# A change to a kernel

A Trainium2 kernel in raw Bass. Each change is traced through the code before it is run; then its result is given, and at the end why.

## The inputs

From the reference program:

~~~python
kernel_name = 'mk_sandwich_d1_jaxref_r4_f09347'
_drawn_inputs = setup_inputs
def setup_inputs(seed: int=0):
    np.random.seed(seed)
    _w = jnp.asarray
    def _L0_attn_setup():
        import jax, jax.numpy as jnp
        import numpy as np
        B, L, D, H = (4, 1024, 512, 16)
        HD = D // H
        EPS = 1e-09
        def phi(x):
            return jax.nn.elu(x) + 1.0
        key = jax.random.key(seed)
        k1, k2, k3 = jax.random.split(key, 3)
        x = jax.random.normal(k1, (B, L, D), dtype=jnp.float32)
        W_qkv = jax.random.normal(k2, (3 * D, D), dtype=jnp.float32) * D ** (-0.5)
        W_out = jax.random.normal(k3, (D, D), dtype=jnp.float32) * D ** (-0.5)
        return {'x': x, 'W_qkv': W_qkv, 'W_out': W_out}
    _L0_attn_in = _L0_attn_setup()
    def _L0_ffn_setup():
        import jax, jax.numpy as jnp
        import numpy as np
        GROUP_SIZE = 64
        def ternary_quant(w_fp32, g=GROUP_SIZE):
            w = w_fp32.astype(jnp.bfloat16)
            w_g = w.reshape(-1, g)
            scale = jnp.clip(jnp.mean(jnp.abs(w_g), axis=-1, keepdims=True), 1e-08, None)
            q = jnp.clip(jnp.round(w_g / scale), -1, 1)
            w_hat = (q * scale).reshape(w.shape)
            return w + jax.lax.stop_gradient(w_hat - w)
        def rms_norm(x):
            eps = jnp.finfo(x.dtype).eps.astype(jnp.float32)
            xf = x.astype(jnp.float32)
            inv = jax.lax.rsqrt(jnp.mean(xf * xf, axis=-1, keepdims=True) + eps)
            return (xf * inv).astype(x.dtype)
        key = jax.random.key(seed)
        k1, k2, k3 = jax.random.split(key, 3)
        B, S, D = (2, 512, 512)
        H = 4 * D
        x = jax.random.normal(k1, (B, S, D), dtype=jnp.float32).astype(jnp.bfloat16)
        w_gate_up = jax.random.normal(k2, (2 * H, D), dtype=jnp.float32) * 0.02
        w_proj = jax.random.normal(k3, (D, H), dtype=jnp.float32) * 0.02
        return {'x': x, 'w_gate_up': w_gate_up, 'w_proj': w_proj}
    _L0_ffn_in = _L0_ffn_setup()
    _d = {'L0_attn_x': _L0_attn_in['x'], 'L0_attn_W_qkv': _L0_attn_in['W_qkv'], 'L0_attn_W_out': _L0_attn_in['W_out'], 'L0_ffn_w_gate_up': _L0_ffn_in['w_gate_up'], 'L0_ffn_w_proj': _L0_ffn_in['w_proj']}
    _x0 = _d['L0_attn_x']
    _d['L0_attn_x'] = jax.random.normal(jax.random.fold_in(jax.random.key(seed), 1), (4, 1024, 512), dtype=_x0.dtype)
    del _x0
    return _d
def setup_inputs(seed=0):
    import zlib
    import numpy as np
    out = dict(_drawn_inputs(seed))
    spreads = {}
    factors = {}
    for name, (base, spread) in spreads.items():
        noise = np.random.default_rng([zlib.crc32(name.encode()), seed]).standard_normal(out[name].shape)
        drawn = base * np.exp(spread * noise) if base else spread * noise
        out[name] = jnp.asarray(drawn.astype(out[name].dtype))
    for name, factor in factors.items():
        out[name] = (out[name] * factor).astype(out[name].dtype)
    return out
~~~

## The kernel

This version passes the check below. Parts that the changes do not touch are left out, as marked.

~~~python
from contextlib import ExitStack
import concourse.bass as bass
from concourse import mybir
F32 = mybir.dt.float32
F32R = mybir.dt.float32r
BF16 = mybir.dt.bfloat16
FP16 = mybir.dt.float16
ALU = mybir.AluOpType
ACT = mybir.ActivationFunctionType
AX_X = mybir.AxisListType.X
P = 128
EPS_LN = 1e-5
# ... lines 13 to 21 left out
def sandwich_kernel(nc, x_in, w_qkv, w_out, w_gu, w_proj, out):
    B, L, D = x_in.shape
# ... lines 24 to 39 left out
    with ctx:
# ... lines 41 to 88 left out
        x1_b = sb("x1_b", [P, NT, D], F32, at_sets + 4 * NT * D)
# ... lines 90 to 139 left out
        TURNED = {0: [2], 1: [3], 2: [4], 3: [5]}
        for m in range(4, MT):
            n = TURNED[m - 1][-1] + 1
            TURNED[m] = [n, n + 1] if m % 2 == 0 else [n]
        assert TURNED[MT - 1] == [NBATCH - 1]
        QW = 2 * N
        QG = QW // GROUP
        RAW = 3
        PARTS = 1
        RING = 6
        raw_q = sb("raw_q", [P, RAW, N], F32)
# ... lines 151 to 160 left out
        raw_q_in = [sem(f"raw_q_in{i}") for i in range(RAW)]
# ... lines 162 to 251 left out
                    yield r, bank, wqkv_hi, wqkv_lo, slice((part * KD + j) * P, (part * KD + j + 1) * P)
                else:
                    yield r, bank, wout_hi, wout_lo, slice((r - NG) * P, (r - NG + 1) * P)
        def half_source(b, i):
            kind, n = BATCHES[b]
            if kind == "gu":
                return w_gu[i * FF + n * P:i * FF + (n + 1) * P, :]
            return w_proj.rearrange("(r p) k -> p r k", p=P)[:, :, (2 * n + i) * P:(2 * n + i + 1) * P]
        def half_place(b, i):
            kind, n = BATCHES[b]
            if kind == "gu":
                return wgu_t[:, :, i * FF + n * P:i * FF + (n + 1) * P]
            return wproj_t[:, 2 * n + i].rearrange("p (r e) -> p r e", e=P)
        def own_instruction(eng):
            eng.sem_inc(passed_pool if eng is nc.gpsimd else passed_dve, 1)
        class Step:
            def __init__(self, which):
                self.odd = which % 2 == 1
                self.att = which < NC
                self.next = which < NC - 1
                self.early = which == NC - 1
                self.last = which == NC
                self.single = E_OUT if self.early else MT
        def run_steps(eng, step):
            for s in range(3, NC + 1):
                step(s, Step(s))
        block = ctx.enter_context(nc.Block())
        @block.sync
        def _(sp):
            def load_raw(i):
                if i < KD:
                    rows = w_qkv.rearrange("(s j p) k -> p j s k", s=3, p=P)[:, i]
                else:
                    rows = w_out.rearrange("(t p) k -> p t k", p=P)
                sp.dma_start(raw_a[i][:], rows).then_inc(raw_a_in[i], 16)
            def load_halves(first, last):
                for n in range(first, last):
                    if n >= RAW:
                        sp.wait_ge(q_wb, n - RAW + 1)
                    src = half_source(n // 2, n % 2)
                    dst = raw_q[:, n % RAW]
                    if len(src.shape) == 3:
                        dst = dst.rearrange("p (r e) -> p r e", e=P)
                    sp.dma_start(dst, src).then_inc(raw_q_in[n % RAW], 16)
            for t in range(NT):
                sp.dma_start(xn[:, t], x_ch[0][:, t]).then_inc(x0_in[t], 16)
            for i in range(KD + 1):
                load_raw(i)
            load_halves(0, RAW)
# ... lines 301 to 311 stand in the diff
            sp.wait_ge(t3_done, 2 * KD)
            sp.dma_start(xn[:], x_ch[2]).then_inc(x_loaded, 16)
            load_halves(34, 2 * NBATCH)
            sp.wait_ge(y_ready, NT)
            sp.wait_ge(kept_x1, 16)
            sp.dma_start(x1[:], out_ch[1]).then_inc(back_x1, 16)
            sp.dma_start(out_ch[0], xn[:]).then_inc(stored, 16)
            sp.wait_ge(stored, 16)
            sp.dma_start(xn[:], x_ch[3]).then_inc(x_loaded, 16)
            def finish(s, do):
                if do.last:
                    for t in range(NT):
                        sp.wait_ge(y_ready, at(NT, s - 1, t))
                        sp.dma_start(out_ch[s - 1][:, t], x1[:, t]).then_inc(stored, 16)
                    return
                sp.wait_ge(y_ready, NT * s)
                if do.att and not do.early:
                    sp.dma_start(x1[:], x_ch[s]).then_inc(xres_loaded, 16)
                sp.dma_start(out_ch[s - 1], xn[:]).then_inc(stored, 16)
            def step(s, do):
                if do.next:
                    sp.wait_ge(t3_done, KD * s)
                    sp.dma_start(xn[:], x_ch[s + 1]).then_inc(x_loaded, 16)
                if do.early:
                    sp.wait_ge(att_hi, KD * (s + 1))
                    sp.wait_ge(att_lo, KD * (s + 1))
                    sp.dma_start(x1_last[:], x_ch[s]).then_inc(xres_loaded, 16)
                finish(s, do)
            sp.wait_ge(back_x1, 16)
            finish(2, Step(2))
            run_steps(sp, step)
            sp.wait_ge(stored, 16 * (NC - 1 + NT))
        @block.tensor
        def _(pe):
            def transpose_raw(first, last):
                for r, bank, _, _, _ in weight_tiles(first, last):
                    i, n = divmod(r, 3) if r < NG else (KD, r - NG)
                    if n == 0:
                        pe.wait_ge(raw_a_in[i], 16)
                    if r >= 8:
                        pe.wait_ge(wa_hi, r - 3)
                        pe.wait_ge(wa_lo, r - 3)
                    elif r >= 4:
                        pe.wait_ge(xt_hi, r - 3)
                        pe.wait_ge(xt_lo, r - 3)
                    for k in range(KD):
                        done = pe.transpose(bank[:, k * P:(k + 1) * P], raw_a[i][:, n, k * P:(k + 1) * P], ident_f[:])
                    done.then_inc(wa_t, 1)
            def transpose_x(c, tiles=range(KD), bank=lambda k: ps[k]):
# ... lines 361 to 592 left out
            def feed_forward_of_both():
# ... lines 594 to 598 left out
                for m in range(BEHIND):
                    first, last = TURNED[m][0], TURNED[m][-1]
# ... lines 601 to 614 left out
                for m in range(BEHIND, MT):
                    first, last = TURNED[m][0], TURNED[m][-1]
# ... lines 617 to 692 left out
        def _(act):
# ... lines 694 to 697 left out
            def cast(b):
                wb = PLACES[b][0]
                if b >= RING:
                    act.wait_ge(q_t, 2 * (b - RING + 1))
                elif b < 4:
                    act.wait_ge(qkv_done, NG)
                else:
                    act.wait_ge(out_done, NT)
                for i in range(2):
                    n = 2 * b + i
                    act.wait_ge(raw_q_in[n % RAW], 16 * (n // RAW + 1))
                    act.activation(wb[:, i * N:(i + 1) * N], raw_q[:, n % RAW], ACT.Copy).then_inc(q_wb, 1)
            def put_half(b, i):
                act.wait_ge(q_t, 2 * b + i + 1)
                src = ps[3][:].rearrange("p (k n) -> p k n", n=P)
                kind, n = BATCHES[b]
                if kind == "gu":
                    act.activation(half_place(b, i), src, ACT.Copy).then_inc(q_out, 1)
                else:
                    if n == 0 and i == 0:
                        act.wait_ge(qkv_done, 2 * NG)
                    act.wait_ge(q_grow, n + 1)
                    act.activation(half_place(b, i), src, ACT.Copy,
                                   scale=grow[:, 2 * n + i:2 * n + i + 1]).then_inc(q_out, 1)
            def turn(b):
                kind, m = BATCHES[b]
                if kind == "gu":
                    act.wait_ge(q_shrink, m // 2 + 1)
                    if m >= 2:
                        act.wait_ge(q_t, 2 * (GU_AT[m - 2] + 1))
                    act.activation(diag[:, m % 2], unit_b[:], ACT.Copy, scale=shrink[:, m:m + 1]).then_inc(q_diag, 1)
            def turn_and_cast(b):
                if b + 2 < NBATCH:
                    turn(b + 2)
                if b + RING < NBATCH:
                    cast(b + RING)
# ... lines 734 to 751 left out
            def out_hi(s, j):
                act.wait_ge(att_out, at(KD, s, j))
                if s == 2:
                    act.wait_ge(FF_SECOND["pr_done"], j + 1)
                if j == 0 and s == 3:
                    act.wait_ge(FF_SECOND["pr_done"], MT)
                if j == 0 and s > 3:
                    act.wait_ge(out_done, NT * s)
                act.activation(outt_of(s, 0)[:, j], sets_of(s)[2][:, j % 2], ACT.Copy).then_inc(att_hi, 1)
            def x3_hi(f, tiles=range(KD), first_bank=0, x=x3t):
                for i, k in enumerate(tiles):
                    act.wait_ge(t3_done, at(KD, f, k))
                    act.activation(x[:, 0, k], ps[first_bank + i][:], ACT.Copy).then_inc(x3t_hi, 1)
            def hidden_gate(s, m, single=MT):
                f = s - 1
                q, c = ffn(f)
                act.wait_ge(q["gate_done"], at(MT, c, m))
                if m < 2:
                    act.wait_ge(q["acc_done"], (MT - 1) * c)
                elif m == 2:
                    act.wait_ge(q["sq_done"], at(MT, c, 0))
                else:
                    act.wait_ge(q["acc_done"], (MT - 1) * c + m - 2)
                if f == 1 and m == 0:
                    act.wait_ge(out_done, 2 * NT)
                act.activation(ht_of(f)[:, m % 2], pair_bank(f, m, 0, single)[:], ACT.Silu,
                               scale=1.0 / SCALE3).then_inc(q["silu_done"], 1)
            def hidden_hi(s, m):
                f = s - 1
                q, c = ffn(f)
                act.wait_ge(q["h_done"], at(MT, c, m))
                if f == 1:
                    if m == 0:
                        act.wait_ge(att_lo, 2 * KD)
                    if m == MT // 4:
                        act.wait_ge(kept_x1, 16)
                    if m == MT // 2:
                        act.wait_ge(FF_MAIN["pr_done"], EARLY)
                    if m == MT // 2 + EARLY:
                        act.wait_ge(ss_done, 1)
                    if m == 3 * MT // 4:
                        act.wait_ge(q_t, 2 * NBATCH)
                else:
                    if f == 0 and m == 0:
                        act.wait_ge(out_done, NT)
                    if f == 0 and m == EARLY:
                        act.wait_ge(out_done, 2 * NT)
                    if m == 0:
                        act.wait_ge(q["pr_done"], MT * c)
                    if m >= (HR + EARLY if f == 0 else HR):
                        act.wait_ge(q["pr_done"], at(MT, c, m - HR))
                act.activation(hid_of(f, 0, m), ht_of(f)[:, m % 2], ACT.Copy).then_inc(q["h_hi"], 1)
            def hidden_square(s, m):
                f = s - 1
                q, c = ffn(f)
                h = ht_of(f)[:, m % 2]
                act.wait_ge(q["h_lo"], at(MT, c, m))
                if m == 0 and f > 1:
                    act.wait_ge(ss_done, f)
                act.activation(acc_of(f)[:] if m == 0 else h, h, ACT.Square, scale=grow[:, m:m + 1]).then_inc(q["sq_done"], 1)
            def hidden(s, m, single=MT):
                hidden_gate(s, m, single)
                hidden_hi(s, m)
                hidden_square(s, m)
            def close(s, do):
                if do.next:
                    act.wait_ge(qkv_done, NG * (s + 1))
                    for k in range(KD):
                        act.wait_ge(t1_done, at(KD, s + 1, k))
                        act.activation(xnt[:, 0, k], ps[k][:], ACT.Copy).then_inc(xt_hi, 1)
            def step(s, do):
                if do.att:
                    features(s, 0), features(s, 1), out_hi(s, 0), features(s, 2)
                    x3_hi(s - 1)
                    out_hi(s, 1), features(s, 3)
                for m in range(MT):
                    hidden(s, m, do.single)
                    if do.early and E_OUT <= m < E_OUT + NT:
                        t = m - E_OUT
                        act.wait_ge(out_done, at(NT, s, t))
                        act.activation(o_last[:, t], ps[2 + t % 2][:], ACT.Copy).then_inc(o_kept, 1)
                    if do.early and m in (E_T3, E_T3 + 1):
                        k = 2 * (m - E_T3)
                        x3_hi(s, (k, k + 1), 2, x3t_last)
                    if m in (3, 5) and do.att:
                        out_hi(s, 1 + m // 2)
                close(s, do)
            def start():
                split_weights(0, 4)
                split_x(0)
                split_weights(4, 4 * KD)
                features(0, 0, True), features(0, 1, True), split_x(1)
                out_hi(0, 0), features(0, 2, True), out_hi(0, 1), features(0, 3, True)
                cast(0), cast(1), out_hi(0, 2), features(1, 0, True)
# ... lines 846 to 853 stand in the diff
                        put_half(b, 0)
                        if n == 0:
                            hidden_hi(1, m)
                        put_half(b, 1)
                        if m > 2:
                            turn_and_cast(b)
# ... lines 860 to 869 stand in the diff
                    hidden_gate(1, m), put_half(first, 0)
                    if n > 0:
                        hidden_square(2, n - 1)
                    hidden_hi(1, m)
                    if last > first:
                        put_half(first, 1)
                    hidden_gate(2, n), put_half(last, int(last == first)), hidden_square(1, m), hidden_hi(2, n)
                    if last > first:
                        put_half(last, 1)
                    for b in TURNED[m]:
                        turn_and_cast(b)
                for i in range(BEHIND):
                    n = MT - BEHIND + i
                    hidden_gate(2, n), hidden_square(2, n - 1)
                    if i < KD:
                        split_x(2, (i,), lambda k: ps[3])
                    hidden_hi(2, n)
                hidden_square(2, MT - 1)
                features(2, 0, True), features(2, 1, True), out_hi(2, 0), features(2, 2, True)
                out_hi(2, 1), features(2, 3, True), out_hi(2, 2), out_hi(2, 3)
                act.wait_ge(qkv_done, 3 * NG)
                split_x(3, bank=lambda k: ps[4 + k])
            start()
            run_steps(act, step)
        @block.gpsimd
        def _(pool):
            for n, (t, v) in enumerate(((ident_f, 0.0), (ident_b, 0.0), (unit_b, 0.0), (ones, 1.0), (mhalf, -0.5), (grs, GROUP * 1e-8))):
                pool.memset(t[:], v).then_inc(setup_done, 1)
            pool.wait_ge(setup_done, 6)
            for t, v in ((ident_f, 1.0), (ident_b, 1.0), (unit_b, UNIT)):
                pool.affine_select(out=t[:], in_=t[:], compare_op=ALU.not_equal, fill=v, base=0,
                                   pattern=[[-1, P]], channel_multiplier=1).then_inc(setup_done, 1)
            def part(a, i):
                return a[:, i * QW // PARTS:(i + 1) * QW // PARTS].rearrange("p (g e) -> p g e", e=GROUP)
            def spread(a, i):
                groups = a[:, i * QG // PARTS:(i + 1) * QG // PARTS]
                return groups.unsqueeze(2).to_broadcast([P, QG // PARTS, GROUP])
            def divide(b):
                wb, yq = PLACES[b]
                pool.wait_ge(q_rec, b + 1)
                for i in range(PARTS):
                    pool.tensor_tensor(part(yq, i), part(wb, i), spread(grs[:, b % RING, :, 0], i), ALU.mult).then_inc(q_y, 1)
            def row_power(i):
                pair = slice(2 * i, 2 * i + 2)
                bound, power, rest = row_bound[:, pair], grow[:, pair], shrink[:, pair]
                pool.wait_ge(q_bound, i + 1)
                pool.tensor_scalar(power, bound, LEADING_BIT, None, ALU.mult).then_inc(q_power, 1)
                pool.wait_ge(q_power, 2 * i + 1)
                pool.tensor_tensor(rest, power, bound, ALU.subtract).then_inc(q_power, 1)
                pool.wait_ge(q_power, 2 * i + 2)
                pool.tensor_tensor(power, power, rest, ALU.subtract).then_inc(q_grow, 1)
            def scale_back(b):
                yq = PLACES[b][1]
                pool.wait_ge(q_tern, b + 1)
                for i in range(PARTS):
                    pool.tensor_tensor(part(yq, i), part(yq, i), spread(gsc[:, b % RING], i), ALU.mult).then_inc(q_wh, 1)
# ... lines 926 to 949 left out
            def scale_back_and_divide(b):
                if b + 2 < NBATCH:
                    scale_back(b + 2)
                if b + 4 < NBATCH:
                    power_and_divide(b + 4)
            def power_and_divide(b):
                divide(b)
                if BATCHES[b][0] == "gu" and BATCHES[b][1] % 2 == 1:
                    row_power(BATCHES[b][1] // 2)
# ... lines 959 to 966 left out
            def norm_x1(s, x1=x1, early=False):
                f = s - 1
                rstd("3", f)
                if early:
                    pool.wait_ge(t3_done, KD * f)
                elif f < 2:
                    pool.wait_ge(t1_done, KD * 2)
                    if f == 1:
                        pool.wait_ge(t3_done, KD)
                else:
                    pool.wait_ge(t1_done, KD * (s + 1))
                    pool.wait_ge(stored, 16 * f)
                own_instruction(pool)
                for t in range(NT):
                    pool.tensor_scalar(xn[:, t], x1[:, t], LN["3"]["rstd"][:, t:t + 1], LN["3"]["nb"][:, t:t + 1],
                                       ALU.mult, ALU.add).then_inc(xn3_ready, 1)
            def add_square(f, m):
                q, c = ffn(f)
                acc = acc_of(f)
                if m >= 1:
                    pool.wait_ge(q["sq_done"], at(MT, c, m))
                    if m > 1:
                        pool.wait_ge(q["acc_done"], (MT - 1) * c + m - 1)
                    pool.tensor_tensor(acc[:], acc[:], ht_of(f)[:, m % 2], ALU.add).then_inc(q["acc_done"], 1)
            def close(s, do):
                f = s - 1
                if s > 1:
                    rstd("f", f)
                x1_of = x1_last if do.last else x1
                y = x1 if do.last else xn
                if do.next:
                    pool.wait_ge(t1_done, KD * (s + 2))
                if s == 1:
                    pool.wait_ge(t1_done, 3 * KD)
                if do.early:
                    pool.wait_ge(t3_done, KD * (s + 1))
                if do.last:
                    pool.wait_ge(y_ready, NT * f)
                for t in range(NT):
                    pool.wait_ge(fin_x, at(NT, f, t))
                    own_instruction(pool)
                    pool.tensor_scalar(y[:, t], x1_of[:, t], 1.0, LN["f"]["nb"][:, t:t + 1], ALU.mult, ALU.add).then_inc(y_ready, 1)
            def step(s, do):
                if do.att:
                    finish_x1(s - 1), numden(s, 0), norm_x1(s), numden(s, 1), numden(s, 2), numden(s, 3)
                for m in range(MT):
                    add_square(s - 1, m)
                    if m == 9 and do.next:
                        norm_x(s + 1)
                    if do.early and m == E_ADD:
                        finish_x1(s, x1_last)
                    if do.early and m == E_NORM:
                        norm_x1(s + 1, x1=x1_last, early=True)
                close(s, do)
            def start():
                norm_x(0), numden(0, 0), norm_x(1), numden(0, 1), numden(0, 2), numden(0, 3)
                numden(1, 0), divide(0), scale_back(0), numden(1, 1), rstd("2", 0), divide(1), row_power(0)
                finish_x1_rows(0), norm_x1(1), scale_back(1), divide(2)
                numden(1, 2), scale_back(2), divide(3), row_power(1)
                scale_back(3), divide(4), numden(1, 3)
# ... lines 1027 to 1041 stand in the diff
                    if TURNED[m][-1] > b:
                        scale_back_and_divide(b + 1)
                    if n > 0:
                        add_square(1, n - 1)
                    if m == MT - 1:
                        norm_x(2)
                for m in range(MT - BEHIND, MT):
                    add_square(1, m - 1)
                    if m == MT - BEHIND + 1:
                        rstd("f", 0)
                add_square(1, MT - 1)
                close(1, Step(1))
                numden(2, 0), numden(2, 1), norm_x(3), numden(2, 2), numden(2, 3)
                close(2, Step(2))
            start()
            run_steps(pool, step)
        @block.vector
        def _(dve):
            def split_weights(first, last):
                for r, bank, hi, lo, cols in weight_tiles(first, last):
                    dve.wait_ge(wa_hi, r + 1)
                    dve.tensor_tensor(lo[:, :, cols], bank[:].rearrange("p (k n) -> p k n", k=KD),
                                      hi[:].bitcast(F32)[:, :, cols], ALU.subtract).then_inc(wa_lo, 1)
            def scale(b):
                if b < NBATCH:
                    scale_sums(b), scale_rest(b)
            def scale_sums(b):
                if b < NBATCH:
                    dve.wait_ge(q_wb, 2 * (b + 1))
                    dve.tensor_reduce(grs[:, b % RING, :, 0], PLACES[b][0][:].rearrange("p (g e) -> p g e", e=GROUP), AX_X, ALU.add,
                                      apply_absolute_value=True).then_inc(q_sum, 1)
            def scale_rest(b):
                if b >= NBATCH:
                    return
                scales = gsc[:, b % RING]
                dve.wait_ge(q_sum, b + 1)
                dve.tensor_reduce(scales, grs[:, b % RING], AX_X, ALU.max).then_inc(q_scale, 1)
                dve.wait_ge(q_scale, b + 1)
                dve.reciprocal(grs[:, b % RING, :, 0], scales).then_inc(q_rec, 1)
                kind, m = BATCHES[b]
                if kind == "gu":
                    dve.tensor_reduce(row_max[:, m], scales.rearrange("p (h g) -> p h g", h=2), AX_X, ALU.max).then_inc(q_max, 1)
                    if m % 2 == 1:
                        dve.wait_ge(q_max, m + 1)
                        dve.tensor_reduce(row_bound[:, m - 1:m + 1], row_max[:, m - 1:m + 1], AX_X, ALU.mult).then_inc(q_bound, 1)
            def row_shrink(i):
                pair = slice(2 * i, 2 * i + 2)
                dve.wait_ge(q_grow, i + 1)
                dve.reciprocal(shrink[:, pair], grow[:, pair]).then_inc(q_shrink, 1)
            def shrink_turned(b):
                if b < NBATCH and BATCHES[b][0] == "gu" and BATCHES[b][1] % 2 == 1:
                    row_shrink(BATCHES[b][1] // 2)
            def ternary(b):
                if b >= NBATCH:
                    return
                y = PLACES[b][1][:]
                dve.wait_ge(q_y, PARTS * (b + 1))
                dve.tensor_scalar(y, y, 1.0 / GROUP, -1.0 / GROUP, ALU.min, ALU.max).then_inc(q_clip, 1)
                dve.wait_ge(q_clip, b + 1)
                dve.tensor_scalar(y, y, ROUND, ROUND, ALU.add, ALU.subtract).then_inc(q_tern, 1)
            def diff(b):
                if b >= NBATCH:
                    return
                wb, yq = PLACES[b]
                dve.wait_ge(q_wh, PARTS * (b + 1))
                dve.tensor_tensor(yq[:], yq[:], wb[:], ALU.subtract).then_inc(q_diff, 1)
            def stats(which, c, src, wait):
# ... lines 1109 to 1121 left out
                else:
                    eps = EPS_LN * (D // HEADS) if which == "2" else EPS_LN
                    scale = SCALE3 ** -2 if which == "3" else 1.0
                    dve.tensor_scalar(q["var"][:], q["mv"][:, :, 1], eps, scale, ALU.add, ALU.mult).then_inc(q["var_s"], 1)
# ... lines 1126 to 1132 left out
            def front(s, j, odd, start=False):
                front_features(s, j)
                front_products(s, j, start)
                front_sums(s, j, odd)
            def front_features(s, j):
                tq, tk, tr, ts = sets_of(s)
                d = j % 2
                dve.wait_ge(phi_act, at(2 * KD, s, 2 * j))
                dve.scalar_tensor_tensor(tq[:, d], tq[:, d], 1.0, tr[:, d], ALU.min, ALU.add).then_inc(phiq, 1)
                dve.wait_ge(phi_act, at(2 * KD, s, 2 * j + 1))
                dve.scalar_tensor_tensor(tk[:, d], tk[:, d], 1.0, ts[:, d], ALU.min, ALU.add).then_inc(phik, 1)
            def front_products(s, j, start=False):
                tq, tk, tr, ts = sets_of(s)
                d = j % 2
                dve.wait_ge(qkv_done, at(NG, s, 3 * j + 2))
                dve.wait_ge(phiq, at(KD, s, j))
                dve.wait_ge(phik, at(KD, s, j))
                dve.tensor_tensor(tr[:, d], tk[:, d], qkv_bank(start, 3 * j + 2)[:], ALU.mult).then_inc(kv_done, 1)
            def front_sums(s, j, odd):
                tq, tk, tr, ts = sets_of(s)
                d = j % 2
                if odd:
                    dve.wait_ge(carry_done, 2 * KD * s)
                one = ones[:, 0:1].to_broadcast([P, N])
                dve.wait_ge(phik, at(KD, s, j))
                dve.tensor_tensor_scan(ts[:, d], one, tk[:, d], carry[:, 1, j:j + 1] if odd else 0.0,
                                       ALU.mult, ALU.add).then_inc(kc_done, 1)
                dve.wait_ge(kv_done, at(KD, s, j))
                dve.tensor_tensor_scan(tr[:, d], one, tr[:, d], carry[:, 0, j:j + 1] if odd else 0.0,
                                       ALU.mult, ALU.add).then_inc(kvc_done, 1)
                dve.wait_ge(kc_done, at(KD, s, j))
                dve.tensor_copy(carry[:, 1, j:j + 1], ts[:, d, N - 1:N]).then_inc(carry_done, 1)
                dve.wait_ge(kvc_done, at(KD, s, j))
                dve.tensor_copy(carry[:, 0, j:j + 1], tr[:, d, N - 1:N]).then_inc(carry_done, 1)
            def back_reciprocal(s, j):
                tq, tk, tr, ts = sets_of(s)
                d = j % 2
                dve.wait_ge(den_ready, at(KD, s, j))
                dve.reciprocal(tk[:, d], tk[:, d]).then_inc(rec_done, 1)
            def back_output(s, j):
                tq, tk, tr, ts = sets_of(s)
                d = j % 2
                dve.wait_ge(num_ready, at(KD, s, j))
                dve.wait_ge(rec_done, at(KD, s, j))
                dve.wait_ge(carry_done, 2 * KD * s + 2 * (j + 1))
                dve.tensor_tensor(tr[:, d], tq[:, d], tk[:, d], ALU.mult).then_inc(att_out, 1)
            def back_lo(s, j):
                tq, tk, tr, ts = sets_of(s)
                d = j % 2
                dve.wait_ge(att_hi, at(KD, s, j))
                if s == 2:
                    dve.wait_ge(FF_SECOND["pr_done"], KD + j + 1)
                dve.tensor_tensor(outt_of(s, 1)[:, j], tr[:, d], outt_of(s, 0).bitcast(F32)[:, j], ALU.subtract).then_inc(att_lo, 1)
            def back_split(s, j):
                back_output(s, j)
                back_lo(s, j)
# ... lines 1189 to 1196 left out
            def stats_x1(f, x1=x1):
                stats("3", f, lambda t: x1[:, t], lambda t: dve.wait_ge(x1_ready, at(NT, f, t)))
# ... lines 1199 to 1202 left out
            def hidden(f, m, single=MT):
                hidden_value(f, m, single)
                hidden_lo(f, m)
            def hidden_value(f, m, single=MT):
                q, c = ffn(f)
                h = ht_of(f)[:, m % 2]
                dve.wait_ge(q["silu_done"], at(MT, c, m))
                dve.wait_ge(q["up_done"], at(MT, c, m))
                dve.tensor_tensor(h, h, pair_bank(f, m, 1, single)[:], ALU.mult).then_inc(q["h_done"], 1)
            def hidden_lo(f, m):
                q, c = ffn(f)
                dve.wait_ge(q["h_hi"], at(MT, c, m))
                dve.tensor_tensor(hid_of(f, 1, m), ht_of(f)[:, m % 2], hid_of(f, 0, m), ALU.subtract).then_inc(q["h_lo"], 1)
# ... lines 1216 to 1241 left out
                stats("f", f, lambda t: ps[4 + t][:], before_tile)
                add_final(f, x1_last if do.last else x1)
                if do.att and not do.early:
                    stats_att(s)
            def step(s, do):
                f = s - 1
                if do.att:
                    front_features(s, 0), add_ln2(f), front_products(s, 0), front_sums(s, 0, do.odd)
                    stats_x1(f), back_reciprocal(s, 0), back_split(s, 0)
                    front(s, 1, do.odd), back_reciprocal(s, 1)
                    x3_lo(f), back_split(s, 1), front(s, 2, do.odd)
                    hidden_value(f, 0, do.single), front_features(s, 3), hidden_lo(f, 0), front_products(s, 3)
                    hidden_value(f, 1, do.single), front_sums(s, 3, do.odd), hidden_lo(f, 1)
                for m in range(MT):
                    if not do.att or m >= 2:
                        hidden(f, m, do.single)
                    if do.early and m == E_STATS2:
                        stats("2", s, lambda t: o_last[:, t], lambda t: dve.wait_ge(o_kept, t + 1))
                    if do.early and m == E_ADD:
                        add_ln2(s, x1_last, lambda t: o_last[:, t])
                    if do.early and m == E_STATS3:
                        stats_x1(s, x1_last)
                    if do.early and m in (E_T3, E_T3 + 1):
                        k = 2 * (m - E_T3)
                        x3_lo(s, (k, k + 1), 2, x3t_last)
                    if do.att and m in (2, 4):
                        back_reciprocal(s, 1 + m // 2)
                    if do.att and m in (3, 5):
                        back_split(s, 1 + m // 2)
                    if m == 8 and do.next:
                        stats_x(s + 1)
                close(s, do)
            def tile(s, j):
                d = (s, j + 1) if j < KD - 1 else (s + 1, 0)
                back_reciprocal(s, j)
                front_features(*d), front_products(*d, True)
                back_output(s, j)
                front_sums(*d, d[0] % 2 == 1)
                back_lo(s, j)
            def start():
                stats_x(0)
                split_weights(0, 4)
                split_x(0)
                split_weights(4, 4 * KD)
                front(0, 0, False, True), stats_x(1)
                tile(0, 0), split_x(1), tile(0, 1), tile(0, 2), tile(0, 3)
                scale(0), tile(1, 0), ternary(0), scale(1)
                stats_att(0)
                add_ln2(0), row_shrink(0), stats_x1(0), diff(0)
# ... lines 1291 to 1314 stand in the diff
                    hidden_value(0, m), diff(b + 1), hidden_lo(0, m), ternary(b + 2)
                    shrink_turned(b + 3), scale(b + 4), hidden_value(1, n)
                    if TURNED[m][-1] > b:
                        diff(b + 2)
                    hidden_lo(1, n)
                    if TURNED[m][-1] > b:
                        ternary(b + 3), shrink_turned(b + 4), scale(b + 5)
                    if m == MT - 2:
                        stats_x(2)
                def before_first(t):
                    if t == 0:
                        dve.wait_ge(FF_MAIN["pr_done"], MT)
                def before_second(t):
                    if t == 0:
                        dve.wait_ge(FF_SECOND["pr_done"], MT)
                for i in range(BEHIND):
                    n = MT - BEHIND + i
                    hidden_value(1, n)
                    if i < KD:
                        split_x(2, (i,), lambda k: ps[3])
                    hidden_lo(1, n)
                    if i == 1:
                        read_square_sums(0)
                        stats("f", 0, lambda t: ps[4 + t][:], before_first)
                    if i == 2:
                        add_final(0)
                front_features(2, 0), read_square_sums(1), front_products(2, 0, True), front_sums(2, 0, False)
                tile(2, 0), stats_x(3), tile(2, 1), tile(2, 2)
                back_reciprocal(2, 3), back_output(2, 3), back_lo(2, 3)
                split_x(3, bank=lambda k: ps[4 + k])
                stats("f", 1, lambda t: ps[t][:], before_second)
                dve.wait_ge(back_x1, 16)
                add_final(1, first_bank=0)
                stats_att(2)
            start()
            run_steps(dve, step)
_INS = ['L0_attn_x', 'L0_attn_W_qkv', 'L0_attn_W_out', 'L0_ffn_w_gate_up', 'L0_ffn_w_proj']
_OUTS = [((4, 1024, 512), 'float32')]
def kernel(**inputs):
    import numpy as _np
    import concourse.bacc as _bacc
    from concourse import mybir as _mybir
    from concourse.bass_utils import run_bass_kernel_spmd as _run
    nc = _bacc.Bacc("TRN2", target_bir_lowering=False, num_devices=1, dynamic_dma_scratch_size=1024)
    arrays, args = {}, []
    for name in _INS:
        a = _np.ascontiguousarray(inputs[name])
        arrays[f"in_{name}_dram"] = a
        args.append(nc.dram_tensor(f"in_{name}_dram", a.shape, _mybir.dt.from_np(a.dtype), kind="ExternalInput").ap())
# ... lines 1364 to 1370 left out
~~~

## The check

Each version is built for the chip and then run in the instruction-level simulator with its race detector on. The run must end, and the outputs must be finite and agree with the reference within bounds. A version can fail by a data race, a semaphore race, a deadlock, NaN or inf, wrong values, a read of memory that it has not written, or a refusal by the build. The simulator fills memory that was never written with NaN and refuses most reads of bytes that still belong to an earlier tile.

## Change 1, to the kernel above

~~~diff
--- before.py
+++ after.py
@@ -301,11 +301,11 @@
             sp.wait_ge(t1_done, KD)
             sp.dma_start(xn[:], x_ch[1]).then_inc(x_loaded, 16)
             sp.dma_start(x1[:], x_ch[0]).then_inc(xres_loaded, 16)
-            load_halves(RAW, 20)
+            load_halves(RAW, 22)
             sp.wait_ge(att_hi, 2 * KD)
             sp.wait_ge(att_lo, 2 * KD)
             sp.dma_start(x1_b[:], x_ch[1]).then_inc(xres_loaded, 16)
-            load_halves(20, 30)
+            load_halves(22, 30)
             sp.wait_ge(x1_ready, 2 * NT)
             sp.dma_start(out_ch[1], x1_b[:]).then_inc(kept_x1, 16)
             load_halves(30, 34)
@@ -846,8 +846,8 @@
                 cast(2), out_hi(0, 3), features(1, 1, True)
                 cast(3), out_hi(1, 0), features(1, 2, True)
                 cast(4), turn(0), turn(1), out_hi(1, 1), put_half(0, 0), put_half(0, 1), features(1, 3, True), cast(5)
-                x3_hi(0), put_half(1, 0), hidden_gate(1, 0), put_half(1, 1), turn(2), turn(3), cast(6), cast(7)
-                hidden_hi(1, 0), put_half(2, 0), put_half(2, 1), cast(8), hidden_square(1, 0), out_hi(1, 2)
+                x3_hi(0), put_half(1, 0), hidden_gate(1, 0), put_half(1, 1), turn(2), turn(3), cast(6)
+                hidden_hi(1, 0), cast(7), put_half(2, 0), put_half(2, 1), cast(8), hidden_square(1, 0), out_hi(1, 2)
                 for m in range(1, BEHIND):
                     hidden_gate(1, m)
                     for n, b in enumerate(TURNED[m]):
@@ -860,10 +860,8 @@
                         else:
                             cast(b + RING)
                     hidden_square(1, m)
-                    if m == 1:
-                        out_hi(1, 3)
                     if m == 2:
-                        turn(5), turn(6)
+                        out_hi(1, 3), turn(5), turn(6)
                 x3_hi(1, first_bank=4, x=x3t_b)
                 for m in range(BEHIND, MT):
                     first, last, n = TURNED[m][0], TURNED[m][-1], m - BEHIND
@@ -1027,15 +1025,18 @@
                 scale_back(4), divide(5), power_and_divide(6), add_square(0, 1)
                 scale_back(5), divide(7), add_square(0, 2), scale_back(6), power_and_divide(8)
                 for m in range(3, BEHIND):
-                    if m == 5:
-                        norm_x1(2, x1_b)
-                    for b in TURNED[m]:
-                        scale_back(b + 2), power_and_divide(b + 4)
-                    add_square(0, m)
+                    b = TURNED[m][0]
+                    scale_back(b + 2)
                     if m == 3:
                         rstd("2", 1)
                     if m == 4:
                         finish_x1_rows(1, x1_b)
+                    power_and_divide(b + 4)
+                    if m == 4:
+                        norm_x1(2, x1_b)
+                    if TURNED[m][-1] > b:
+                        scale_back(b + 3), power_and_divide(b + 5)
+                    add_square(0, m)
                 for m in range(BEHIND, MT):
                     b, n = TURNED[m][0], m - BEHIND
                     scale_back_and_divide(b), add_square(0, m)
@@ -1291,24 +1292,24 @@
                 back_reciprocal(1, 1), ternary(1), scale(2), back_output(1, 1)
                 front_features(1, 2), back_lo(1, 1), front_products(1, 2, True), x3_lo(0), diff(1)
                 front_sums(1, 2, True), scale(3), ternary(2)
-                hidden_value(0, 0), diff(2), back_reciprocal(1, 2), row_shrink(1), ternary(3), hidden_lo(0, 0), scale(4)
-                front_features(1, 3), front_products(1, 3, True), back_output(1, 2), front_sums(1, 3, True), back_lo(1, 2)
-                diff(3), ternary(4), scale(5), hidden_value(0, 1), back_reciprocal(1, 3)
-                hidden_lo(0, 1), scale(6), back_split(1, 3)
-                diff(4), ternary(5), scale(7), hidden_value(0, 2), row_shrink(2), hidden_lo(0, 2)
+                hidden_value(0, 0), row_shrink(1), diff(2), ternary(3), hidden_lo(0, 0), scale(4)
+                back_reciprocal(1, 2), front_features(1, 3), front_products(1, 3, True), back_output(1, 2)
+                diff(3), ternary(4), hidden_value(0, 1), back_lo(1, 2), front_sums(1, 3, True)
+                scale(5), hidden_lo(0, 1), scale(6), diff(4), ternary(5), scale(7)
+                back_reciprocal(1, 3), hidden_value(0, 2), row_shrink(2), hidden_lo(0, 2), back_split(1, 3)
                 diff(5), ternary(6), scale(8)
                 for m in range(3, BEHIND):
                     b = TURNED[m][0]
-                    if m == 5:
-                        stats_x1(1, x1_b)
                     hidden_value(0, m), diff(b + 1), hidden_lo(0, m), ternary(b + 2)
-                    shrink_turned(b + 3), scale(b + 4)
-                    if TURNED[m][-1] > b:
-                        diff(b + 2), ternary(b + 3), shrink_turned(b + 4), scale(b + 5)
                     if m == 3:
                         stats_att(1, 4)
                     if m == 4:
                         add_ln2(1, x1_b, lambda t: ps[4 + t][:])
+                    shrink_turned(b + 3), scale(b + 4)
+                    if m == 4:
+                        stats_x1(1, x1_b)
+                    if TURNED[m][-1] > b:
+                        diff(b + 2), ternary(b + 3), shrink_turned(b + 4), scale(b + 5)
                 x3_lo(1, first_bank=4, x=x3t_b)
                 for m in range(BEHIND, MT):
                     n, b = m - BEHIND, TURNED[m][0]
~~~

### Trace

**1. The hunks.**
- SP: the split of the raw-half loads before the `x1_b` load moves from 20 to 22 (`raw_q`, `q_wb`, `raw_q_in`).
- ACT: `cast(7)` moves behind `hidden_hi(1, 0)`. `out_hi(1, 3)` moves from the end of m = 1 to the end of m = 2, before `turn(5), turn(6)`.
- Pool: inside the m loop, `rstd("2", 1)`, `finish_x1_rows(1, x1_b)` and `norm_x1(2, x1_b)` move ahead of divides. `norm_x1` goes from the start of m = 5 into m = 4.
- DVE: the tail of attention chunk 1 is re-interleaved with `scale`, `diff`, `ternary` and `hidden`. `stats_att`, `add_ln2` and `stats_x1` come earlier.

No tile, bank, shape or semaphore is new. The danger is a wait cycle or a lost order.

**2. Constants.** D = 512 gives KD = 4; L = 1024 and the four chunks of 512 rows give NT = 4. Hidden width 2048 gives MT = 16, and NG = 12. TURNED is 0:[2], 1:[3], 2:[4], 3:[5], 4:[6,7], 5:[8]. `cast(b)` produces halves 2b and 2b+1 and leaves `q_wb` at 2b+2.

**3. SP against ACT: does the later `out_hi(1, 3)` starve the loader?** At m = 2 ACT runs `cast(4 + RING)` = `cast(10)`, which waits for halves 20 and 21, and only then `out_hi(1, 3)`. SP's `sp.wait_ge(att_hi, 2 * KD)` needs 8, so with the split at 20 this would be a cycle. With 22, n = 20 needs `q_wb` >= 18 (`cast(8)` complete) and n = 21 needs 19 (first half of `cast(9)`, issued at m = 1). Both loads precede the `att_hi` wait. Then `cast(11)` wants halves 22 and 23, which come after the `x1_b` load, and by then `out_hi(1, 3)` has been issued. The cycle is avoided by exactly the right number.

**4. `cast(7)`.** Its wait is `q_t` >= 4, already met by `put_half(1, 1)`. Halves 14 and 15 need `q_wb` 12 and 13. `scale(7)` is the DVE user and comes much later. No issue.

**5. DVE, first new row.** `row_shrink(1)` needs `q_grow` 2, from Pool's `numden(1, 2), scale_back(2), divide(3), row_power(1)`. These need `front_sums(1, 2)`, `ternary(2)` and `scale(3)`, all earlier on DVE. ACT's `turn(2), turn(3)` need `q_shrink` 2 and stand before `hidden_hi(1, 0)`, for which `hidden_lo(0, 0)` waits; `row_shrink(1)` precedes that. `scale(4)` needs `q_wb` 10, before any of this.

**6. Second and third rows.** `back_reciprocal(1, 2)` needs `numden(1, 2)`, done. `back_output(1, 2)` needs carry 8 + 6 = 14, given by `front_sums(1, 2)`. `diff(3)` and `ternary(4)` need Pool's `scale_back(3), divide(4)`, which stand before `numden(1, 3)`. So Pool parks at `numden(1, 3)` until `front_sums(1, 3)`. Does anything in between need Pool further on? `hidden_value(0, 1)` waits for `hidden_gate(1, 1)`, behind `out_hi(1, 2)` (given by `back_output(1, 2)`) and `hidden_square(1, 0)` (given by `hidden_lo(0, 0)`). For m < 2 its own acc wait is zero. Then `back_lo(1, 2)` has its `att_hi`, and `front_sums(1, 3)` releases Pool. Sets of j = 2 use d = 0 and those of j = 3 use d = 1, so the swapped order of `back_lo(1, 2)` and `front_sums(1, 3)` touches different slices.

**7. Fourth row.** `scale(5)` and `scale(6)` need casts 5 and 6. `hidden_lo(0, 1)` needs ACT's `put_half(3, 0)`, whose batch has `diff(3)` and `turn(3)`. `diff(4)` follows `scale_back(4)`, and `ternary(5)` follows `divide(5)`, with `q_rec` 6 from `scale(5)`. Pool's `power_and_divide(6)` has `q_rec` 7 from `scale(6)`. `scale(7)` has `cast(7)`.

**8. Fifth row, where `back_split(1, 3)` now follows `hidden_lo(0, 2)`.** `hidden_value(0, 2)` needs `hidden_gate(1, 2)`, waiting `sq_done` 1. `hidden_lo(0, 2)` needs `put_half(4, 0)` (`diff(4)` issued) and `hidden_hi(1, 2)`. ACT then does `put_half(4, 1)`, `cast(10)` and `hidden_square(1, 2)`, and `out_hi(1, 3)` waits for `att_out` 8 from `back_output(1, 3)`. No cycle among these three queues.

Two conditions lie in unseen lines. `hidden_hi` has `if f == 0 and m == EARLY: act.wait_ge(out_done, 2 * NT)`. If EARLY were 2, `hidden_hi(1, 2)` would wait for an output projection that needs `out_hi(1, 3)`, later on the same queue. The old order, with `out_hi(1, 3)` after m = 1, shows EARLY is at least 2. The wait ladder of f = 1 (m = 8, 8 + EARLY, 12) fits 2, 3 or 4. Likewise, the place of chunk 1's projection on PE is left out: ahead of gate m = 2 it would close a cycle. Neither is settled by printed lines.

**9. `turn(5), turn(6)`.** At most `q_shrink` 3 is needed if these are gate-up rows 4 and 5. `row_shrink(2)` precedes `hidden_lo(0, 2)` and needs `row_power(2)`, reached in step 7. Order holds.

**10. Loop, m = 3 (b = 5).** `stats_att(1, 4)` now precedes `scale(9)`. It needs chunk 1's projection, whose operands are ready since `back_split(1, 3)`; `scale(9)` feeds only Pool's `power_and_divide(9)`. Pool runs `scale_back(7)` (after `ternary(7)`), `rstd("2", 1)` (after `stats_att`), then `power_and_divide(9)` (after `scale(9)`). Both queues put these in the same order.

**11. Loop, m = 4 (b = 6).** DVE: `ternary(8)`, `add_ln2`, `shrink_turned(9)`, `scale(10)`, `stats_x1`, `diff(8)`, `ternary(9)`, `scale(11)`. Pool: `scale_back(8)`, `finish_x1_rows`, `power_and_divide(10)`, `norm_x1`, `scale_back(9)`, `power_and_divide(11)`, `add_square(0, 4)`. `stats_x1` waits `x1_ready`, given by `finish_x1_rows`, ahead of which Pool needs only `add_square(0, 3)`, `ternary(8)` and `add_ln2`. `norm_x1` waits for `stats_x1`, and Pool's divide before it needs `scale(10)`, which precedes `stats_x1`. `diff(8)` needs `scale_back(8)`, done; `scale_back(9)` needs `ternary(9)`, which does not need Pool past `divide(9)`. If batch 8 is gate-up, ACT's `turn(8)` waits `q_shrink` 4, given by `shrink_turned(9)` ahead of `stats_x1`. No crossing.

**12. m = 5 and the SP tail.** Loads 22 to 29 need `q_wb` up to 27, the first half of `cast(13)`, on ACT at m = 4. SP then waits `x1_ready` 8, given at m = 4. Nothing needs half 30 earlier.

**13. Races.** `norm_x1(2, x1_b)` writes `xn` after `t1_done` 8 and `t3_done` 4, waits that travel with it. `x1_b` overlays the attention sets, but its load still waits for `att_hi` and `att_lo` 8, the last reads of the chunk's result. Ring slots of `grs` and `gsc` for batch b+6 are written only after `cast`, which is gated by `q_t`. The Trainium skill's vector engine page warns that a same-engine read-after-write needs a semaphore; `stats_x1` keeps its `x1_ready` wait after `add_ln2`.

**14. Weighing.** The printed queues contain no cycle and every moved access keeps its guard. The riskiest move is `out_hi(1, 3)` behind `cast(10)`, closed by `load_halves(RAW, 22)`. The remaining risk is deadlock through EARLY or the PE position. A pass is the forecast, with deadlock as the alternative.

Verdict before the run: it passes the check (chance of passing: 68 in 100).

### Result

The version passed the check.

## Why change 1 passed

A near version deadlocked:

~~~text
DeadlockException: Deadlock detected!
simulate(): machine quiescent with 17 timeline(s) still parked — deadlock:
  core 0 I-1007: parked on SemWait { wait: SyncWait { sync_type: semaphore, id: 174, ant_name: Some("att_hi"), wait_mode: sem_ge_imm, wait_value: Some(8), wait_reg: None }, receive_overhead_ns: 12 }
  core 0 I-10135: parked on SemWait { wait: SyncWait { sync_type: semaphore, id: 174, ant_name: Some("att_hi"), wait_mode: sem_ge_imm, wait_value: Some(8), wait_reg: None }, receive_overhead_ns: 7 }
[cut]
~~~

From that version to this one:

~~~diff
--- before.py
+++ after.py
@@ -302,9 +302,9 @@
             sp.dma_start(xn[:], x_ch[1]).then_inc(x_loaded, 16)
             sp.dma_start(x1[:], x_ch[0]).then_inc(xres_loaded, 16)
-            load_halves(RAW, 20)
+            load_halves(RAW, 22)
             sp.wait_ge(att_hi, 2 * KD)
             sp.wait_ge(att_lo, 2 * KD)
             sp.dma_start(x1_b[:], x_ch[1]).then_inc(xres_loaded, 16)
-            load_halves(20, 30)
+            load_halves(22, 30)
             sp.wait_ge(x1_ready, 2 * NT)
             sp.dma_start(out_ch[1], x1_b[:]).then_inc(kept_x1, 16)
~~~

The delicate place is `out_hi(1, 3)`, moved from the end of m = 1 to the end of m = 2 on ACT. Within m = 2, `cast(b + RING)` with b = 4 is `cast(10)`, and it waits for halves 20 and 21 before ACT can reach `out_hi(1, 3)`.

SP loads those halves. `load_halves(RAW, 22)` puts both ahead of `sp.wait_ge(att_hi, 2 * KD)`. The later one needs `q_wb` >= 21 - 3 + 1 = 19, the first half of `cast(9)`, which ACT issues at m = 1. So SP never needs `out_hi(1, 3)` in order to deliver what `cast(10)` waits for. Half 22 belongs to `cast(11)` at m = 3, behind `out_hi(1, 3)`.

The near version differs only in stopping at 20. SP then waits for `att_hi` 8 before loading half 20, while ACT waits in `cast(10)` for that half, and the eighth `att_hi` increment stands behind it. The message shows two waits parked on `att_hi` at 8, I-1007 and I-10135. One is likely the SP wait and the other likely `back_lo(1, 3)`; the message names no engine. In the kernel before the change the split at 20 was safe because `out_hi(1, 3)` preceded `cast(10)`. The rule comes from the code's in-order queues and the message.

On a chip. No chip run of this version is shown, and a pass in the simulator leaves that open.

The trace in hindsight. The forecast was right. Step 3 decided it, and its cycle is the one the near version met.

Step 2, "the four chunks of 512 rows give NT = 4", is false: 4 * 1024 = 4096 rows make eight chunks of 512, and NT is 512 / 128 = 4.

Step 3, "avoided by exactly the right number", holds only as a lower bound: 22 is the smallest split that avoids it. Half 22 needs `q_wb` 20, from `cast(9)`, so a split at 23 also escapes this cycle (not run).

Step 8 left EARLY and the place of chunk 1's projection on PE open; the pass settles that EARLY is not 2 and that the projection closes no cycle. Steps 9 and 11 rested on batch kinds in left-out lines. Step 10, "`scale(9)` feeds only Pool's `power_and_divide(9)`", is false: `scale(9)` also writes the `gsc` slot that `scale_back(9)` reads at m = 4. The order still holds, since `scale_back(9)` waits for `ternary(9)`, which waits for `divide(9)`.

To carry over. When an instruction that releases a loader's wait moves later on its queue, list the loads needed by everything now ahead of it and check that the loader issues them before that wait.
